# A change to a kernel

A Trainium2 kernel in raw Bass. Each change is traced through the code before it is run; then its result is given, and at the end why.

## The inputs

From the reference program:

~~~python
kernel_name = 'mk_flamingo_gated_d2_seqx_r4_91c05a'
~~~

The reference program's inputs, by name, type and shape:

~~~text
x: float32 [16, 256, 256]
ctx_1024: float32 [16, 256, 256]
g_xattn: float32 [2]
g_ffn: float32 [2]
L0_xattn_W_q: float32 [256, 1024]
L0_xattn_W_k: float32 [256, 64]
L0_xattn_W_v: float32 [256, 64]
L0_xattn_W_o: float32 [1024, 256]
L0_ffn_U1: float32 [256, 64]
L0_ffn_V1: float32 [64, 1024]
L0_ffn_b1: float32 [1024]
L0_ffn_U2: float32 [1024, 64]
L0_ffn_V2: float32 [64, 256]
L0_ffn_b2: float32 [256]
L1_xattn_Wq: float32 [256, 256]
L1_xattn_bq: float32 [256]
L1_xattn_Wk: float32 [256, 256]
L1_xattn_bk: float32 [256]
L1_xattn_Wv: float32 [256, 256]
L1_xattn_bv: float32 [256]
L1_ffn_w_gate: float32 [1024, 256]
L1_ffn_w_up: float32 [1024, 256]
L1_ffn_w_down: float32 [256, 1024]
~~~

## The kernel

This version passes the check below. Parts that the changes do not touch are left out, as marked.

~~~python
from contextlib import ExitStack
import concourse.bass as bass
from concourse import mybir
F32 = mybir.dt.float32
F32R = mybir.dt.float32r
BF16 = mybir.dt.bfloat16
ALU = mybir.AluOpType
ACT = mybir.ActivationFunctionType
AXX = mybir.AxisListType.X
P = 128
LN_EPS = 1e-5
CLIP = 1e-5
MASKED = -1e30
ROUND = 1.5 * 2.0**23
CREDIT = 64
def nth(n):
    return n + CREDIT
def flamingo(nc, x, ctx, g_xattn, g_ffn, Wq0, Wk0, Wv0, Wo0, U1, V1, b1, U2, V2, b2,
             Wq1, bq1, Wk1, bk1, Wv1, bv1, Wg, Wu, Wd, out):
    NB, SEQ, D = x.shape
    DK = Wk0.shape[1]
    PAIRS = Wq0.shape[1] // (2 * DK)
    FF = V1.shape[1]
    TB = SEQ // P
    KD = D // P
    KF = FF // P
    NT = NB * TB
    assert (SEQ, D, DK, PAIRS) == (256, 256, 64, 8) and NB % 2 == 0
    with ExitStack() as whole:
        def sb(name, shape, dt=F32, scope=whole):
            return scope.enter_context(nc.sbuf_tensor(name, shape, dt))
        def sem(name):
            return whole.enter_context(nc.semaphore(name))
        banks = whole.enter_context(nc.psum_tensor("banks", [P, 8, 512], F32))
        bank = [banks[:, i, :] for i in range(8)]
        x_all = sb("x_all", [P, NT, D])
        ident = sb("ident", [P, P])
        ident16 = sb("ident16", [P, P], BF16)
        gates = sb("gates", [P, 4])
        half = sb("half", [P, 4])
        credits = []
        pool_goes, dve_goes, sp_goes = sem("pool_goes"), sem("dve_goes"), sem("sp_goes")
        def counted(name):
            s = sem(name)
            credits.append(s)
            return s
        R = U1.shape[1]
# ... lines 48 to 52 left out
        V1H, V1L = (sb(n, [P, FF], F32R) for n in ("V1H", "V1L"))
# ... lines 54 to 75 left out
        def magnitudes(act, i, unused):
            act.wait_ge(w4_in[i], 16)
            act.activation(unused[:, :], raw[:, i, :], ACT.Abs, accum_out=part[:, i:i + 1]).then_inc(t_part, 1)
        CH = 512
        CT = CH // P
        NC = NT // CT
# ... lines 82 to 84 left out
        def tiles(c, j=0, n=CT):
            return x_all[:, bass.ds(c * CT + j, n), :]
        def chunk_stats(dve, c):
            dve.wait_ge(n_xn, nth(c))
            for t in range(CT):
                dve.bn_stats(fst6[:, t, :], x_all[:, c * CT + t, :])
            dve.drain()
            for t in range(CT):
                i = dve.bn_aggr(fmv[:, t, :], fst6[:, t, :])
            i.then_inc(n_stats, 1)
        def chunk_root(pool, c):
            pool.wait_ge(n_stats, nth(c + 1))
            pool.sem_inc(pool_goes, 1)
            pool.tensor_scalar(fve[:, :], fmv[:, :, 1], LN_EPS, 1.0, ALU.add, ALU.mult).then_inc(n_eps, 1)
            pool.wait_ge(n_eps, nth(c + 1))
            pool.tensor_tensor(frs[:, :], fve[:, :], half[:, 0:CT], ALU.pow).then_inc(n_rstd, 1)
        def chunk_normalise(dve, c):
            dve.wait_ge(n_rstd, nth(c + 1))
            dve.wait_ge(f_xT, nth(c))
            for t in range(CT):
                i = dve.tensor_scalar(fxn[:, t, :], x_all[:, c * CT + t, :], fmv[:, t, 0:1], frs[:, t:t + 1],
                                      ALU.subtract, ALU.mult)
# ... lines 107 to 117 left out
        def batch_stats(dve, b):
            dve.wait_ge(m_xn, nth(b))
            for t in range(TB):
                dve.bn_stats(mst6[:, t, :], x_all[:, b * TB + t, :])
            dve.drain()
            for t in range(TB):
                i = dve.bn_aggr(mmv[:, t, :], mst6[:, t, :])
            i.then_inc(m_stats, 1)
        def batch_normalise(pool, b):
            x_b = x_all[:, bass.ds(b * TB, TB), :]
            pool.wait_ge(m_stats, nth(b + 1))
            pool.sem_inc(pool_goes, 1)
            pool.tensor_scalar(mve[:, :], mmv[:, :, 1], LN_EPS, 1.0, ALU.add, ALU.mult).then_inc(m_eps, 1)
            pool.wait_ge(m_eps, nth(b + 1))
            pool.tensor_tensor(mrs[:, :], mve[:, :], half[:, 0:TB], ALU.pow).then_inc(m_rstd, 1)
            pool.tensor_tensor(mxc[:, :, :], x_b, mmv[:, :, 0:1].to_broadcast([P, TB, D]), ALU.subtract).then_inc(m_xc, 1)
# ... lines 134 to 137 left out
            pool.sem_inc(pool_goes, 1)
            pool.tensor_tensor(mxn[:, :, :], mxc[:, :, :], mrs[:, :].unsqueeze(2).to_broadcast([P, TB, D]),
                               ALU.mult).then_inc(m_xn, 1)
            pool.tensor_tensor(x_b, x_b, gbv[:, :].unsqueeze(1).to_broadcast([P, TB, D]),
                               ALU.add).then_inc(m_bias, 1)
# ... lines 143 to 156 left out
        V1R = raw[:, 2, KD * 2 * R:KD * 2 * R + FF]
        V2R = raw[:, 2, KD * 2 * R + FF:KD * 2 * R + FF + D]
# ... lines 159 to 168 left out
        def high_part(act, i):
            src, high, low, landed, n = splits[i]
            act.wait_ge(landed, n)
            act.activation(high, src, ACT.Copy).then_inc(w_high, 1)
# ... lines 173 to 178 left out
        stats_done, var_eps, rstd_done, xc_done, xn_done = (counted(n) for n in (
            "stats_done", "var_eps", "rstd_done", "xc_done", "xn_done"))
        xT_mm, xT_high, xT_low = counted("xT_mm"), counted("xT_high"), counted("xT_low")
        cT_mm, cT_high, cT_low = counted("cT_mm"), counted("cT_high"), counted("cT_low")
        kv_mm, kv_done, v_mm, v_done = (counted(n) for n in ("kv_mm", "kv_done", "v_mm", "v_done"))
        q_mm, q_done = counted("q_mm"), counted("q_done")
        s_mm, max_done, exp_done, inv_done, norm_done = (counted(n) for n in (
            "s_mm", "max_done", "exp_done", "inv_done", "norm_done"))
        s_odd = counted("s_odd")
        pT_mm, pT_even, pT_odd = counted("pT_mm"), counted("pT_even"), counted("pT_odd")
        pv_mm, o_high, o_low = counted("pv_mm"), counted("o_high"), counted("o_low")
        wo_mm, x_done = counted("wo_mm"), counted("x_done")
        first_credits = list(credits)
        credits.clear()
        n_stats, n_eps, n_rstd, n_xn, n_bias = (counted(n) for n in ("n_stats", "n_eps", "n_rstd", "n_xn", "n_bias"))
        f_xT, f_xTH, f_xTL = counted("f_xT"), counted("f_xTH"), counted("f_xTL")
        f_p, f_pH, f_pL = counted("f_p"), counted("f_pH"), counted("f_pL")
        f_h, f_gelu, f_q, f_qH, f_qL = (counted(n) for n in ("f_h", "f_gelu", "f_q", "f_qH", "f_qL"))
        f_v, f_res = counted("f_v"), counted("f_res")
        second_credits = list(credits)
        credits.clear()
        m_stats, m_eps, m_rstd, m_xc, m_xn, m_bias = (counted(n) for n in (
            "m_stats", "m_eps", "m_rstd", "m_xc", "m_xn", "m_bias"))
        a_xT, a_xTH, a_xTL = (counted(n) for n in ("a_xT", "a_xTH", "a_xTL"))
        a_q, a_qH, a_qL, a_v, a_vb, a_u = (counted(n) for n in ("a_q", "a_qH", "a_qL", "a_v", "a_vb", "a_u"))
        a_s, a_max, a_bias, a_exp, a_inv, a_pT, a_pTs, a_o, a_res = (counted(n) for n in (
            "a_s", "a_max", "a_bias", "a_exp", "a_inv", "a_pT", "a_pTs", "a_o", "a_res"))
        a_row = counted("a_row")
        c_in = [sem("c_in0"), sem("c_in1")]
# ... lines 208 to 216 stand in the diff
        z_hq, z_hT, z_hTs, z_d, z_res = (counted(n) for n in ("z_hq", "z_hT", "z_hTs", "z_d", "z_res"))
        later_credits = list(credits)
        def wq_view(w):
            return w.rearrange("(k p) n -> p k n", p=P)
        ctx_sb = sb("ctx_sb", [P, 2, TB, D], F32, p1)
        xc, xn = sb("xc", [P, TB, D], F32, p1), sb("xn", [P, TB, D], F32, p1)
# ... lines 223 to 232 left out
        negmax = sb("negmax", [P, 8, TB], F32, p1)
        rowsum = sb("rowsum", [P, 8, TB], F32, p1)
        rowinv = sb("rowinv", [P, 8, TB], F32, p1)
        BLK = 3 * P
        probs = sb("probs", [P, 8, BLK], F32, p1)
        probsT = sb("probsT", [P, 2, 2, BLK], F32, p1)
# ... lines 239 to 244 stand in the diff
        prep_bank, s_bank, pT_bank, o_bank, wo_bank = bank[0], bank[1:4], bank[4:6], bank[6], bank[7]
        xy_bank, p_bank, h_bank, qq_bank = bank[1:3], bank[3], (bank[0], bank[4], bank[5], bank[6]), bank[7]
        def inside(c0, k, n):
            return not isinstance(c0, int) or 0 <= c0 + k < n
        def last(b0, k, n):
            return isinstance(b0, int) and b0 + k == NB - n
# ... lines 251 to 253 left out
        SCALE = float(D) ** -0.5
# ... lines 255 to 273 left out
            return t[:, :].rearrange("p (k n) -> p k n", k=2)
        p3.close()
        p2.close()
        p4 = ExitStack()
        WgT, WuT = (sb(n, [P, KD, FF], BF16, p4) for n in ("WgT", "WuT"))
# ... lines 279 to 294 stand in the diff
        stored = [sem("stored0"), sem("stored1")]
        xq_bank, g_banks, u_banks, hT_banks, d_bank = bank[0], banks[:, 3:5, :], banks[:, 5:7, :], banks[:, 1:3, :], bank[7]
        HALF = KF * P
# ... lines 298 to 304 stand in the diff
        def of_x(t, n):
            return t[:, n % 2, 0:1]
        def of_h(t, n):
            return t[:, (n + 1) % 2, 1:2]
        def chunks(bank2):
            return bank2.rearrange("p h (k n) -> p (h k) n", n=P)
        p4.close()
# ... lines 312 to 338 left out
        with nc.Block() as block:
            @block.sync
            def _(sp):
                def load(b, par):
# ... lines 343 to 345 left out
                    sp.dma_start(x_all[:, bass.ds(b * TB, TB), :],
# ... lines 347 to 393 left out
                def store(b, half_, before):
                    sp.wait_ge(z_res, nth(b + 1))
                    sp.wait_ge(z_resd, nth(b + 1))
                    sp.sem_inc(sp_goes, 1)
                    if before is not None:
                        sp.wait_ge(stored[half_], before)
                    sp.dma_start(out_v[:, bass.ds(b * TB, TB), :], x_all[:, bass.ds(b * TB, TB), :]).then_inc(stored[half_], 16)
# ... lines 401 to 408 left out
            def _(pool):
                def root(b):
                    pool.wait_ge(stats_done, nth(b + 1))
                    pool.sem_inc(pool_goes, 1)
                    pool.tensor_scalar(vare[:, :], meanvar[:, :, 1], LN_EPS, 1.0, ALU.add, ALU.mult).then_inc(var_eps, 1)
                    pool.wait_ge(var_eps, nth(b + 1))
                    pool.tensor_tensor(rstd[:, :], vare[:, :], half[:, 0:TB], ALU.pow).then_inc(rstd_done, 1)
                def layernorm(b):
                    pool.wait_ge(rstd_done, nth(b + 1))
                    pool.wait_ge(xT_mm, nth(b))
                    pool.sem_inc(pool_goes, 1)
                    pool.tensor_tensor(xc[:, :, :], x_all[:, bass.ds(b * TB, TB), :],
                                       meanvar[:, :, 0:1].to_broadcast([P, TB, D]), ALU.subtract).then_inc(xc_done, 1)
                    pool.wait_ge(xc_done, nth(b + 1))
                    pool.tensor_tensor(xn[:, :, :], xc[:, :, :], rstd[:, :].unsqueeze(2).to_broadcast([P, TB, D]),
                                       ALU.mult).then_inc(xn_done, 1)
                def normalise(b0, p, pr):
                    pool.wait_ge(inv_done, nth((b0 * QB + p) * 2 + pr + 1))
                    pool.sem_inc(pool_goes, 1)
                    for h in range(2):
                        r = slot(p, pr, h)
                        pool.tensor_scalar(probs[:, r, 0:P], probs[:, r, 0:P], rowinv[:, r, 0:1], 1.0, ALU.mult, ALU.mult)
                        pool.tensor_scalar(probs[:, r, P:BLK], probs[:, r, P:BLK], rowinv[:, r, 1:2], 1.0,
                                           ALU.mult, ALU.mult).then_inc(norm_done, 1)
                def quantise(i, part_):
                    cols = slice(part_ % 2 * (KF * D // 2), (part_ % 2 + 1) * (KF * D // 2))
                    if part_ < 2:
                        pool.wait_ge(t_mean, 3)
                        pool.tensor_scalar(raw[:, i, cols], raw[:, i, cols], wscale[:, i:i + 1], ROUND, ALU.mult, ALU.add).then_inc(t_quant, 1)
                    else:
                        pool.wait_ge(t_quant, 4 * i + part_ - 1)
                        pool.tensor_scalar(ternary[i][:, cols], raw[:, i, cols], -ROUND, 1.0, ALU.add, ALU.mult).then_inc(t_quant, 1)
                def bias(c):
                    pool.wait_ge(biases_scaled, 2)
                    pool.wait_ge(n_xn, nth(c + 1))
                    pool.tensor_tensor(tiles(c), tiles(c), gb2[:, :].unsqueeze(1).to_broadcast([P, CT, D]),
                                       ALU.add).then_inc(n_bias, 1)
                def scale_biases():
                    pool.wait_ge(gates_done, 1)
                    pool.wait_ge(w2_in[3], 48)
                    pool.tensor_scalar(gb2[:, :], gb2[:, :], gates[:, 2:3], 1.0, ALU.mult, ALU.mult).then_inc(biases_scaled, 1)
                    pool.wait_ge(w3_in[3], 48)
                    pool.tensor_scalar(gbv[:, :], gbv[:, :], gates[:, 1:2], 1.0, ALU.mult, ALU.mult).then_inc(biases_scaled, 1)
                def step(b0, r):
                    if there(b0, r):
                        normalise(b0, r, 1)
                    if at(b0, r, NQ - 7):
                        for s in second_credits:
                            pool.sem_inc(s, CREDIT)
# ... lines 458 to 460 left out
                    if at(b0, r, NQ - 3):
                        bias(0)
# ... lines 463 to 471 left out
                pool.memset(ident[:, :], 0.0).then_inc(const_done, 1)
                pool.memset(mask[:, :], 0.0).then_inc(const_done, 1)
                pool.memset(half[:, :], -0.5).then_inc(const_done, 1)
                pool.wait_ge(const_done, 3)
                pool.affine_select(out=ident[:, :], in_=ident[:, :], compare_op=ALU.not_equal, fill=1.0,
# ... lines 477 to 480 left out
                for s in first_credits:
                    pool.sem_inc(s, CREDIT)
                root(0)
                layernorm(0)
                pool.tensor_copy(ident16[:, :], ident[:, :]).then_inc(const_bf16, 1)
# ... lines 486 to 488 left out
                bias(1)
                chunk_root(pool, 2)
                for c in range(NC):
                    if chunk(c + 1) and c > 0:
                        bias(c + 1)
                    if chunk(c + 3):
                        chunk_root(pool, c + 3)
                    if c == 0:
                        for s in later_credits:
                            pool.sem_inc(s, CREDIT)
# ... lines 499 to 504 stand in the diff
                        pool.wait_ge(a_row, nth(2 * (b + 3)))
# ... lines 506 to 513 stand in the diff
                        pool.sem_inc(pool_goes, 1)
                        pool.tensor_scalar(zxn[:, n % 4, :], zxn[:, n % 4, :], of_x(zsc2, n), ROUND, ALU.mult, ALU.add).then_inc(z_xq, 1)
# ... lines 516 to 548 stand in the diff
            def _(act):
                def xT(b, par):
                    act.wait_ge(xT_mm, nth(b + 1))
                    act.activation(xTH[:, par, :, :], prep_bank[:, :].rearrange("p (k n) -> p k n", k=KD), ACT.Copy).then_inc(xT_high, 1)
                def cT(b):
                    act.wait_ge(cT_mm, nth(b + 1))
                    if not isinstance(b, int) or b > 0:
                        act.wait_ge(c_kept, b * 32)
                    act.activation(cTH[:, :, :], prep_bank[:, :].rearrange("p (k n) -> p k n", k=KD), ACT.Copy).then_inc(cT_high, 1)
                def kv(b, par):
                    act.wait_ge(kv_mm, nth(b + 1))
                    for h in range(2):
                        act.activation(k_sb[h * DK:(h + 1) * DK, par, :], prep_bank[0:DK, 0:SEQ], ACT.Copy)
                    act.wait_ge(v_mm, nth(b))
                    act.activation(vT_sb[:, :], prep_bank[:, 0:SEQ], ACT.Copy).then_inc(kv_done, 1)
                def v(b, par):
                    act.wait_ge(v_mm, nth(b + 1))
                    act.activation(v_sb[:, par, :].rearrange("p (t n) -> p t n", t=TB),
                                   prep_bank[:, SEQ:2 * SEQ].rearrange("p (t n) -> p t n", t=TB)[:, :, DK:P], ACT.Copy).then_inc(v_done, 1)
                def q(b0, p):
# ... lines 569 to 571 left out
                    act.activation(q_sb[:, :, :], prep_bank[:, :].rearrange("p (a n) -> p a n", a=2), ACT.Copy,
                                   scale=DK ** -0.5).then_inc(q_done, 1)
                def exp(b0, p, pr, h):
# ... lines 575 to 577 left out
                    act.activation(probs[:, r, 0:P], probs[:, r, 0:P], ACT.Exp, bias=negmax[:, r, 0:1], scale=-1.0,
                                   accum_out=rowsum[:, r, 0:1])
                    act.activation(probs[:, r, P:BLK], probs[:, r, P:BLK], ACT.Exp, bias=negmax[:, r, 1:2], scale=-1.0,
                                   accum_out=rowsum[:, r, 1:2]).then_inc(exp_done, 1)
                def pT(b0, p, pr):
                    act.wait_ge(pT_mm, nth((b0 * QB + p) * 4 + 2 * pr + 2))
                    act.activation(probsT[:, pr, 1, :], pT_bank[1][:, 0:BLK], ACT.Copy).then_inc(pT_odd, 1)
                def o(b0, p):
                    act.wait_ge(pv_mm, nth(b0 * QB + p + 1))
                    act.activation(oH[:, :, :], o_bank[:, :].rearrange("p (a n) -> p a n", a=2), ACT.Copy).then_inc(o_high, 1)
                def gelu(c, f):
                    act.wait_ge(f_h, nth(KF * c + f + 1))
                    act.activation(fh[:, c % 2 * KF + f, :], h_bank[f % 4][:, :], ACT.Gelu_apprx_tanh, bias=b1T[:, f:f + 1]).then_inc(f_gelu, 1)
                def chunk_high(c):
                    act.wait_ge(f_xT, nth(c + 1))
                    for j in range(KD):
                        act.activation(fxH[:, j, :], xy_bank[j][:, :], ACT.Copy).then_inc(f_xTH, 1)
                def p_high(c):
                    act.wait_ge(f_p, nth(c + 1))
                    act.activation(fps[:, c % 2, :], p_bank[:, :], ACT.Copy).then_inc(f_pH, 1)
                def step(b0, r):
# ... lines 599 to 609 left out
                    if at(b0, r, NQ - 4):
                        act.wait_ge(u_T, 1)
                        act.activation(flat(wqT), prep_bank[:, :], ACT.Copy).then_inc(u_qT, 1)
                    if there(b0, r):
                        pT(b0, r, 0)
                    if at(b0, r, NQ - 1):
                        chunk_high(0)
                        act.wait_ge(u_mm, 1)
                        act.activation(flat(wqkH), prep_bank[:, :], ACT.Copy).then_inc(u_high, 1)
# ... lines 619 to 638 left out
                def x3(b, par):
                    act.wait_ge(a_xT, nth(b + 1))
                    act.activation(axH[:, par, :, :], halves(xT_b), ACT.Copy).then_inc(a_xTH, 1)
                def q3(b):
                    act.wait_ge(a_q, nth(b + 1))
                    for m in range(KD):
                        act.activation(aqH[:, m, :], q_b[:, m * SEQ:(m + 1) * SEQ], ACT.Identity, bias=keyT[:, m:m + 1]).then_inc(a_qH, 1)
                def exp3(b, par):
                    act.wait_ge(a_bias, nth(b + 1))
                    for t in range(TB):
                        act.activation(ap_[:, t, :], s_bank3[par][:, t * SEQ:(t + 1) * SEQ], ACT.Exp, bias=abias[:, t:t + 1],
                                       scale=SCALE, accum_out=asum[:, t:t + 1]).then_inc(a_exp, 1)
                def values3(b):
# ... lines 652 to 657 stand in the diff
                cT(0)
                xT(0, 0)
                high_part(act, WQ)
                act.wait_ge(gates_in, 32)
                act.activation(gates[:, :], gates[:, :], ACT.Tanh).then_inc(gates_done, 1)
                kv(0, 0)
# ... lines 664 to 667 left out
                for c in range(NC + 1):
# ... lines 669 to 679 left out
                    if chunk(c - 1):
                        act.wait_ge(f_q, nth(c))
                        act.activation(fqH[:, :], qq_bank[:, :], ACT.Copy).then_inc(f_qH, 1)
# ... lines 683 to 694 left out
                def half_weight(w):
                    act.wait_ge(t_turn, 2 * w + 1)
                    act.activation(flat(turned[w])[:, 0:HALF], turn_bank[2 * w][:, :].bitcast(BF16), ACT.Copy).then_inc(t_act, 1)
                def step4(i):
                    n = i + 2
                    if tile(n):
                        act.wait_ge(z_xT, nth(n + 1))
                        act.wait_ge(z_u, nth(n - 1))
                        act.activation(zxT[:, n % 2, :, :], xq_bank[:, 0:D].rearrange("p (k n) -> p k n", k=KD), ACT.Copy,
                                       bias=-ROUND).then_inc(z_xTs, 1)
                    n = i + 1
                    if tile(n):
                        act.wait_ge(z_h2, nth(n))
# ... lines 708 to 714 stand in the diff
                        act.activation(zhT[:, n % 2, :, :], chunks(hT_banks), ACT.Copy, bias=-ROUND).then_inc(z_hTs, 1)
# ... lines 716 to 728 stand in the diff
                        x3(b + 2, par)
                    if inside(b0, k + 1, NB):
                        q3(b + 1)
                    if inside(b0, k, NB):
                        act.wait_ge(a_pT, nth(b + 1))
                        act.activation(apT[:, :, :], halves(pT_b), ACT.Copy).then_inc(a_pTs, 1)
                    if last(b0, k, 3):
# ... lines 736 to 741 stand in the diff
                        half_weight(2)
                        step4(-2)
                    if inside(b0, k + 1, NB):
                        values3(b + 1)
                    if last(b0, k, 2):
                        act.activation(warm[:, :], gates[:, 0:1], ACT.Silu)
                        act.wait_ge(t_rnd, 1)
                loop3(act, step3)
                loop4(step4, -1)
            @block.vector
            def _(dve):
                def stats(b, par):
                    dve.wait_ge(x_in[par], 16 * (b // 2 + 1) if isinstance(b, int) else (b - par) * 8 + 16)
                    dve.wait_ge(xn_done, nth(b))
                    for t in range(TB):
                        dve.bn_stats(stats6[:, t, :], x_all[:, b * TB + t, :])
                    dve.drain()
                    for t in range(TB):
                        i = dve.bn_aggr(meanvar[:, t, :], stats6[:, t, :])
# ... lines 761 to 770 left out
                def rowmax(b0, p, pr):
                    u = b0 * QB + p
                    dve.wait_ge(s_mm, nth(u + 1))
                    for h in range(2):
                        r = slot(p, pr, h)
                        first, second = s_at[(pr, h)]
                        dve.wait_ge(pT_mm, nth((u - 2) * 4 + 2 * pr + h + 1))
                        dve.sem_inc(dve_goes, 1)
                        dve.tensor_tensor_reduce(probs[:, r, 0:P], first, mask[:, P:2 * P], -1.0, -MASKED * 10,
                                                 ALU.add, ALU.min, negmax[:, r, 0:1])
                        dve.tensor_tensor_reduce(probs[:, r, P:BLK], second, mask[:, :], -1.0, -MASKED * 10,
                                                 ALU.add, ALU.min, negmax[:, r, 1:2]).then_inc(max_done, 1)
# ... lines 783 to 791 left out
                def residual(b):
                    dve.wait_ge(wo_mm, nth((b + 1) * QB))
                    dve.scalar_tensor_tensor(out=x_all[:, bass.ds(b * TB, TB), :].rearrange("p t d -> p (t d)"),
                                             in0=wo_bank[:, :], scalar=gates[:, 0:1],
                                             in1=x_all[:, bass.ds(b * TB, TB), :].rearrange("p t d -> p (t d)"),
                                             op0=ALU.mult, op1=ALU.add).then_inc(x_done, 1)
                def add_chunk(c):
                    dve.wait_ge(n_bias, nth(c + 1))
                    for j in range(2):
                        dve.wait_ge(f_v, nth(2 * c + j + 1))
                        dve.scalar_tensor_tensor(out=tiles(c, 2 * j, 2).rearrange("p t d -> p (t d)"), in0=xy_bank[j][:, :],
                                                 scalar=gates[:, 2:3], in1=tiles(c, 2 * j, 2).rearrange("p t d -> p (t d)"),
                                                 op0=ALU.mult, op1=ALU.add).then_inc(f_res, 1)
                def means():
                    dve.wait_ge(t_total, 1)
                    dve.tensor_scalar(wmean[:, :], qq_bank[:, 0:3], 1.0 / (D * FF), CLIP, ALU.mult, ALU.max).then_inc(t_mean, 1)
                    dve.wait_ge(t_mean, 1)
                    dve.reciprocal(wscale[:, :], wmean[:, :]).then_inc(t_mean, 1)
                    dve.tensor_scalar(dmean[:, :], wmean[:, 2:3], gates[:, 3:4], None, ALU.mult).then_inc(t_mean, 1)
# ... lines 811 to 818 left out
                def step(b0, r):
# ... lines 820 to 853 left out
                    if at(b0, r, NQ - 3):
                        dve.wait_ge(w3_in[3], 48)
                        for j in range(KD):
                            i = dve.tensor_copy(bkB[:, j, :], bkT[:, j:j + 1].to_broadcast([P, P]))
# ... lines 858 to 875 left out
                def q_low3(b):
                    for m in range(KD):
                        dve.wait_ge(a_qH, nth(KD * b + KD))
                        dve.scalar_tensor_tensor(out=aqL[:, m, :], in0=q_b[:, m * SEQ:(m + 1) * SEQ], scalar=keyT[:, m:m + 1],
                                                 in1=aqH[:, m, :].bitcast(F32), op0=ALU.add, op1=ALU.subtract).then_inc(a_qL, 1)
                def x_low3(b, par):
                    low(a_xTH, b + 1, axL[:, par, :, :], halves(xT_b), axH[:, par, :, :], a_xTL)
                def maxima(b, par):
                    dve.wait_ge(a_s, nth(b + 1))
                    dve.tensor_reduce(aneg[:, :], halves(s_bank3[par]), AXX, ALU.max, negate=True).then_inc(a_max, 1)
# ... lines 886 to 889 left out
                    dve.scalar_tensor_tensor(out=abias[:, :], in0=anm[:, :], scalar=SCALE, in1=ausc[:, par, :],
                                             op0=ALU.mult, op1=ALU.add).then_inc(a_bias, 1)
                def row_products(b, par):
                    dve.wait_ge(m_xn, nth(b + 1))
                    dve.wait_ge(a_u, nth(TB * b))
                    for t in range(TB):
                        dve.scalar_tensor_tensor(out=adot[:, t, :], in0=mxn[:, t, :], scalar=1.0, in1=rowW[:, :], op0=ALU.mult,
                                                 op1=ALU.mult, accum_out=au[:, par, t:t + 1]).then_inc(a_u, 1)
                    dve.wait_ge(a_u, nth(TB * (b + 1)))
                    dve.tensor_scalar(au[:, par, :], au[:, par, :], rowC[:, 0:1], None, ALU.add).then_inc(a_row, 1)
                    dve.wait_ge(a_row, nth(2 * b + 1))
                    dve.tensor_scalar(ausc[:, par, :], au[:, par, :], SCALE, None, ALU.mult).then_inc(a_row, 1)
# ... lines 902 to 940 left out
                x_low3(1, 1)
                add_chunk(NC - 1)
                maxima(0, 0)
                row_products(2, 0)
                def half_weight(w):
# ... lines 946 to 977 stand in the diff
                        if x:
                            dve.wait_ge(z_max, nth(i + 5))
                            dve.wait_ge(z_deq, nth(i + 3))
                            dve.wait_ge(z_xq, nth(i + 3))
                        if h:
                            dve.wait_ge(z_h, nth(i + 2))
                            dve.wait_ge(z_rd, nth(i))
                            dve.wait_ge(z_hq, nth(i))
                        dve.tensor_scalar(zdq2[:, i % 2, cols], zmax2[:, cols], CLIP, 1.0 / QMAX, ALU.max, ALU.mult).then_inc(z_dq, 1)
                        dve.wait_ge(z_dq, nth(i + 5))
                        dve.reciprocal(zsc2[:, i % 2, cols], zdq2[:, i % 2, cols]).then_inc(z_sc, 1)
                def step3(b0, k):
# ... lines 990 to 1004 stand in the diff
                        dve.reciprocal(ainv[:, :], asum[:, :]).then_inc(a_inv, 1)
                    if inside(b0, k + 1, NB):
                        q_low3(b + 1)
                    if inside(b0, k + 2, NB):
                        x_low3(b + 2, par)
                    if inside(b0, k + 1, NB):
                        maxima(b + 1, 1 - par)
                    for i in range(3):
                        if last(b0, k, 6 - i):
                            dve.wait_ge(t_quant, 4 * i + 4)
                            dve.tensor_scalar(ternary[i][:, :], ternary[i][:, :], -1.0, 1.0, ALU.max, ALU.min).then_inc(t_clip, 1)
                    if inside(b0, k + 3, NB):
                        row_products(b + 3, 1 - par)
                    if last(b0, k, 3):
                        half_weight(0)
                        step4(-4)
                    if last(b0, k, 2):
                        half_weight(1)
                        step4(-3)
                        half_weight(2)
                    if last(b0, k, 1):
                        step4(-2)
                loop3(dve, step3)
                loop4(step4, -1)
            @block.tensor
            def _(pe):
                def turn(src, k):
                    for t in range(TB):
                        i = pe.transpose(prep_bank[:, k * SEQ + t * P:k * SEQ + (t + 1) * P], src[:, t, k * P:(k + 1) * P], ident[:, :])
# ... lines 1034 to 1055 left out
                def v(b):
                    pe.wait_ge(kv_done, nth(b + 1))
                    for t in range(TB):
                        i = pe.transpose(prep_bank[:, SEQ + t * P:SEQ + (t + 1) * P], vT_sb[:, t * P:(t + 1) * P], ident[:, :])
                    i.then_inc(v_mm, 1)
                def q(b0, p):
# ... lines 1062 to 1075 left out
                    for pr in range(2):
                        cols = slice((2 * j + pr) * P, (2 * j + pr + 1) * P)
# ... lines 1078 to 1084 left out
                def scores(b0, p):
# ... lines 1086 to 1091 left out
                    for even, odd in (((0, 0), (0, 1)), ((0, 1), (0, 0)), ((1, 0), (1, 1)), ((1, 1), (1, 0))):
                        for h, (pr, t) in enumerate((even, odd)):
                            rows = slice(h * DK, h * DK + DK)
                            if (pr, t, h) == (1, 1, 0):
                                pe.wait_ge(s_odd, nth(u + 1))
                            i = pe.matmul(s_at[(pr, h)][t], q_sb[rows, pr, t * P:(t + 1) * P],
                                          k_sb[rows, par, 0:(t + 1) * P], start=True, stop=True)
# ... lines 1099 to 1101 left out
                def pT(b0, p, pr):
                    u = b0 * QB + p
                    for h in range(2):
# ... lines 1105 to 1107 left out
                        for n, c in enumerate((0, P, 2 * P)):
                            i = pe.transpose(pT_bank[h][:, n * P:(n + 1) * P], probs[:, r, c:c + P], ident[:, :])
# ... lines 1110 to 1138 left out
                def turn_chunk(c):
# ... lines 1140 to 1145 left out
                    for j in range(KD):
                        for t in range(CT):
                            i = pe.transpose(xy_bank[j][:, t * P:(t + 1) * P], fxn[:, t, j * P:(j + 1) * P], ident[:, :])
# ... lines 1149 to 1160 left out
                def up1(c, f):
# ... lines 1162 to 1167 left out
                    cols = slice(f * P, (f + 1) * P)
                    pe.matmul(h_bank[f % 4][:, :], V1H[:, cols], fps[:, c % 2, :], start=True, stop=False)
                    pe.matmul(h_bank[f % 4][:, :], V1L[:, cols], fps[:, c % 2, :], start=False, stop=True).then_inc(f_h, 1)
                def down2(c):
# ... lines 1172 to 1178 left out
                    for f in range(KF):
                        rows = slice((f % 2) * R, (f % 2) * R + R)
# ... lines 1181 to 1196 left out
                def turn_weights(w):
                    pe.wait_ge(w3_in[w], 16)
                    for j in range(KD):
                        for m in range(KD):
                            i = pe.transpose(prep_bank[:, j * D + m * P:j * D + (m + 1) * P],
                                             w3R[w][:, m, j * P:(j + 1) * P], ident[:, :])
# ... lines 1203 to 1229 left out
                def keep_clock(n):
                    for _ in range(n):
                        pe.transpose(wo_bank[:, 0:P], ident[:, :], ident[:, :])
# ... lines 1233 to 1278 left out
                def turn3(dst, src):
                    for j in range(KD):
                        for t in range(TB):
                            i = pe.transpose(dst[:, j * SEQ + t * P:j * SEQ + (t + 1) * P], src[:, t, j * P:(j + 1) * P], ident[:, :])
# ... lines 1283 to 1344 left out
                def turn_half(i, half_):
                    for n in range(KF):
                        at = half_ * KF + n
                        rows, cols = (at % KF, at // KF) if i < 2 else (at % KD, at // KD)
                        c = rows * KD + cols if i < 2 else rows * KF + cols
# ... lines 1350 to 1358 left out
                def step4(i):
                    n = i + 1
                    if tile(n):
                        pe.wait_ge(z_xTs, nth(n + 1))
                        pe.wait_ge(z_silu, nth(n))
                        if n == 0:
                            pe.wait_ge(t_act, 3)
                            pe.wait_ge(t_dve, 1)
                            pe.wait_ge(a_vb, nth(NB))
                        wide(g_banks, n, WgT, z_g)
                    n = i + 2
                    if tile(n):
                        pe.wait_ge(z_xq, nth(n + 1))
                        pe.wait_ge(z_xTs, nth(n))
# ... lines 1373 to 1386 stand in the diff
                        pe.wait_ge(z_h2, nth(n))
# ... lines 1388 to 1394 stand in the diff
                        for j in range(KF):
                            m = pe.matmul(d_bank[:, 0:D], zhT[:, n % 2, j, :], WdT[:, j, :], start=(j == 0), stop=(j == KF - 1))
                        m.then_inc(z_d, 1)
                def step3(b0, k):
                    b, par = b0 + k, k % 2
                    nxt = 1 - par
                    if inside(b0, k + 2, NB):
# ... lines 1402 to 1404 left out
                    if last(b0, k, 3):
# ... lines 1406 to 1408 left out
                    if inside(b0, k + 1, NB):
# ... lines 1410 to 1412 left out
                    if last(b0, k, 2):
# ... lines 1414 to 1417 left out
                    if inside(b0, k, NB):
# ... lines 1419 to 1422 left out
                        for j in range(TB):
                            for t in range(TB):
                                i = pe.transpose(pT_b[:, j * SEQ + t * P:j * SEQ + (t + 1) * P], ap_[:, t, j * P:(j + 1) * P], ident[:, :])
                        i.then_inc(a_pT, 1)
                    if inside(b0, k + 1, NB):
# ... lines 1428 to 1430 left out
                    if inside(b0, k + 1, NB):
# ... lines 1432 to 1434 left out
                    if last(b0, k, 3):
                        pe.wait_ge(t_act, 1)
                        turn_half(0, 1)
                    if last(b0, k, 2):
# ... lines 1439 to 1442 left out
                        step4(-2)
                    if last(b0, k, 1):
                        step4(-1)
                    if inside(b0, k, NB):
                        pe.wait_ge(a_pTs, nth(b + 1))
                        pe.wait_ge(a_vb, nth(b + 1))
                        pe.wait_ge(a_res, nth(TB * b))
# ... lines 1450 to 1455 left out
                loop4(step4, 0)
# ... lines 1457 to 1475 left out
~~~

## The check

Each version is built for the chip and then run in the instruction-level simulator with its race detector on. The run must end, and the outputs must be finite and agree with the reference within bounds. A version can fail by a data race, a semaphore race, a deadlock, NaN or inf, wrong values, a read of memory that it has not written, or a refusal by the build. The simulator fills memory that was never written with NaN and refuses most reads of bytes that still belong to an earlier tile.

## Change 1, to the kernel above

~~~diff
--- before.py
+++ after.py
@@ -208,9 +208,9 @@
         c_kept = sem("c_kept")
         t_ones, t_part, t_total, t_mean, t_quant, t_clip, t_turn, t_act, t_dve, t_rnd = (sem(n) for n in (
             "t_ones", "t_part", "t_total", "t_mean", "t_quant", "t_clip", "t_turn", "t_act", "t_dve", "t_rnd"))
-        z_stats, z_eps, z_rstd, z_xn, z_max, z_dq, z_xq = (counted(n) for n in (
-            "z_stats", "z_eps", "z_rstd", "z_xn", "z_max", "z_dq", "z_xq"))
-        z_dq0, z_deq, z_h2, z_rd, z_nm, z_xm = (counted(n) for n in ("z_dq0", "z_deq", "z_h2", "z_rd", "z_nm", "z_xm"))
+        z_xn, z_max, z_dq, z_xq = (counted(n) for n in ("z_xn", "z_max", "z_dq", "z_xq"))
+        z_dq0, z_deq, z_h2, z_rd, z_xm = (counted(n) for n in ("z_dq0", "z_deq", "z_h2", "z_rd", "z_xm"))
+        r_mean, r_sq, r_eps, r_rstd = (counted(n) for n in ("r_mean", "r_sq", "r_eps", "r_rstd"))
         z_zd, z_sc, z_resd = counted("z_zd"), counted("z_sc"), counted("z_resd")
         z_xT, z_xTs, z_g, z_u, z_silu, z_h, z_hmax, z_hdq = (counted(n) for n in (
             "z_xT", "z_xTs", "z_g", "z_u", "z_silu", "z_h", "z_hmax", "z_hdq"))
@@ -239,6 +239,8 @@
         oH, oL = (sb(n, [P, 2, SEQ], F32R, p1) for n in ("oH", "oL"))
         p1.close()
         ternary = [sb(n, [P, KF * D], BF16) for n in ("wgQ", "wuQ", "wdQ")]
+        zsum, zmean, zsq, zvar, zrstd = (sb(n, [P, NT]) for n in ("zsum", "zmean", "zsq", "zvar", "zrstd"))
+        squares = sb("squares", [P, D])
         p2 = ExitStack()
         fh = sb("fh", [P, 2 * KF, CH], F32, p2)
         fqH, fqL = (sb(n, [P, CH], F32R, p2) for n in ("fqH", "fqL"))
@@ -279,16 +281,13 @@
         WdT = sb("WdT", [P, KF, D], BF16, p4)
         rnd = sb("rnd", [P, 1], F32, p4)
         warm = sb("warm", [P, 1], F32, p4)
-        zst6 = sb("zst6", [P, 6], F32, p4)
-        zmv = sb("zmv", [P, 2, 2], F32, p4)
-        zve, zrs, znm = (sb(n, [P, 1], F32, p4) for n in ("zve", "zrs", "znm"))
         zmax2 = sb("zmax2", [P, 2], F32, p4)
         zdq2, zsc2 = (sb(n, [P, 2, 2], F32, p4) for n in ("zdq2", "zsc2"))
         zdeq = sb("zdeq", [P, 3, 2], F32, p4)
         zrd = sb("zrd", [P, 4], F32, p4)
         zxn = sb("zxn", [P, 4, D], F32, p4)
         zxT = sb("zxT", [P, 2, KD, P], BF16, p4)
-        zg, zh = sb("zg", [P, 2, 512], F32, p4), sb("zh", [P, 2, FF], F32, p4)
+        zg, zh = sb("zg", [P, 2, 512], F32, p4), sb("zh", [P, 3, FF], F32, p4)
         zd = sb("zd", [P, 2, D], F32, p4)
         zhT = sb("zhT", [P, 2, KF, P], BF16, p4)
         QMAX = 127.0
@@ -298,7 +297,7 @@
         turned = (WgT, WuT, WdT)
         turn_bank = (bank[5], bank[5], bank[5], bank[6], bank[3], bank[5])
         def loop4(step, first):
-            for i in range(first, NT + 3):
+            for i in range(first, NT + 4):
                 step(i)
         def tile(n):
             return 0 <= n < NT
@@ -499,6 +498,15 @@
                     if 6 <= c <= 7:
                         batch_normalise(pool, c - 6)
                 batch_normalise(pool, 2)
+                groups = (0, NB // 2, NB - 2, NB - 1)
+                def row_scales(g):
+                    b, end = groups[g], (groups + (NB,))[g + 1]
+                    rows = slice(b * TB, end * TB)
+                    pool.wait_ge(r_sq, nth(TB * end))
+                    pool.sem_inc(pool_goes, 1)
+                    pool.tensor_scalar(zvar[:, rows], zsq[:, rows], 1.0 / D, LN_EPS, ALU.mult, ALU.add).then_inc(r_eps, 1)
+                    pool.wait_ge(r_eps, nth(g + 1))
+                    pool.tensor_tensor(zrstd[:, rows], zvar[:, rows], half[:, 0:1].to_broadcast([P, (end - b) * TB]), ALU.pow).then_inc(r_rstd, 1)
                 def step3(b0, k):
                     b = b0 + k
                     if b < 12:
@@ -506,8 +514,16 @@
                         quantise(b // 4, b % 4)
                     if inside(b0, k + 3, NB):
                         batch_normalise(pool, b + 3)
+                    if last(b0, k, 4):
+                        row_scales(0)
+                    if last(b0, k, 1):
+                        row_scales(1)
                 loop3(pool, step3)
                 def step4(i):
+                    if i == 1:
+                        row_scales(2)
+                    if i == 3:
+                        row_scales(3)
                     n = i + 3
                     if tile(n):
                         pool.wait_ge(z_sc, nth(n + 1))
@@ -516,33 +532,26 @@
                         pool.wait_ge(z_h2, nth(n - 2))
                         pool.sem_inc(pool_goes, 1)
                         pool.tensor_scalar(zdeq[:, n % 3, :], wmean[:, 0:2], of_x(zdq2, n), 1.0, ALU.mult, ALU.mult).then_inc(z_deq, 1)
+                    n = i - 4
+                    if tile(n) and n % 2 == 0:
+                        pool.wait_ge(z_zd, nth(n // 2 + 1))
+                        pool.sem_inc(pool_goes, 1)
+                        pool.tensor_tensor(x_all[:, n, :], x_all[:, n, :], zd[:, n // 2 % 2, :], ALU.add).then_inc(z_res, 1)
                     n = i + 5
                     if tile(n):
-                        pool.wait_ge(z_stats, nth(n + 1))
-                        pool.sem_inc(pool_goes, 1)
-                        pool.tensor_scalar(zve[:, :], zmv[:, n % 2, 1:2], LN_EPS, 1.0, ALU.add, ALU.mult).then_inc(z_eps, 1)
-                        pool.wait_ge(z_eps, nth(n + 1))
-                        pool.tensor_tensor(zrs[:, :], zve[:, :], half[:, 0:1], ALU.pow).then_inc(z_rstd, 1)
-                        pool.wait_ge(z_rstd, nth(n + 1))
+                        pool.wait_ge(r_rstd, nth(sum(n >= first_ * TB for first_ in groups)))
                         pool.wait_ge(z_xT, nth(n - 3))
                         pool.sem_inc(pool_goes, 1)
-                        pool.tensor_scalar(zxn[:, n % 4, :], x_all[:, n, :], zrs[:, 0:1], 0.0, ALU.mult, ALU.add).then_inc(z_xm, 1)
-                        pool.tensor_scalar(znm[:, :], zmv[:, n % 2, 0:1], zrs[:, 0:1], -1.0, ALU.mult, ALU.mult).then_inc(z_nm, 1)
+                        pool.tensor_scalar(zxn[:, n % 4, :], x_all[:, n, :], zmean[:, n:n + 1], 1.0, ALU.add, ALU.mult).then_inc(z_xm, 1)
                         pool.wait_ge(z_xm, nth(n + 1))
-                        pool.wait_ge(z_nm, nth(n + 1))
                         pool.sem_inc(pool_goes, 1)
-                        pool.tensor_scalar(zxn[:, n % 4, :], zxn[:, n % 4, :], znm[:, 0:1], 1.0, ALU.add, ALU.mult).then_inc(z_xn, 1)
+                        pool.tensor_scalar(zxn[:, n % 4, :], zxn[:, n % 4, :], zrstd[:, n:n + 1], 0.0, ALU.mult, ALU.add).then_inc(z_xn, 1)
                     n = i
                     if tile(n):
                         pool.wait_ge(z_dq, nth(n + 4))
                         pool.wait_ge((z_zd, z_resd)[n % 2], nth(n // 2 - 1))
                         pool.sem_inc(pool_goes, 1)
                         pool.tensor_scalar(zrd[:, n % 4:n % 4 + 1], of_h(zdq2, n), dmean[:, 0:1], 1.0, ALU.mult, ALU.mult).then_inc(z_rd, 1)
-                    n = i - 3
-                    if tile(n) and n % 2 == 0:
-                        pool.wait_ge(z_zd, nth(n // 2 + 1))
-                        pool.sem_inc(pool_goes, 1)
-                        pool.tensor_tensor(x_all[:, n, :], x_all[:, n, :], zd[:, n // 2 % 2, :], ALU.add).then_inc(z_res, 1)
                 pool.memset(rnd[:, :], ROUND).then_inc(t_rnd, 1)
                 loop4(step4, -5)
             @block.scalar
@@ -652,6 +661,16 @@
                     act.wait_ge(a_v, nth(b + 1))
                     act.wait_ge(a_o, nth(TB * b))
                     act.activation(av[:, :, :], halves(v_b), ACT.Identity, scale=gates[:, 1:2]).then_inc(a_vb, 1)
+                def row_squares(b):
+                    pair = slice(b * TB, (b + 1) * TB)
+                    act.wait_ge(a_res, nth(TB * (b + 1)))
+                    act.activation(zmean[:, pair], zsum[:, pair], ACT.Copy, scale=-1.0 / D).then_inc(r_mean, 1)
+                    act.wait_ge(r_mean, nth(b + 1))
+                    for t in range(TB):
+                        n = b * TB + t
+                        act.wait_ge(r_sq, nth(n))
+                        act.activation(squares[:, :], x_all[:, n, :], ACT.Square, bias=zmean[:, n:n + 1],
+                                       accum_out=zsq[:, n:n + 1]).then_inc(r_sq, 1)
                 act.dma_start(gates[:, 0:2], g_xattn.partition_broadcast(P)).then_inc(gates_in, 16)
                 act.dma_start(gates[:, 2:4], g_ffn.partition_broadcast(P)).then_inc(gates_in, 16)
                 high_part(act, WKV)
@@ -708,7 +727,7 @@
                         act.wait_ge(z_deq, nth(n + 1))
                         act.wait_ge(z_g, nth(n + 1))
                         act.activation(zg[:, :, :], g_banks, ACT.Silu, scale=zdeq[:, n % 3, 0:1]).then_inc(z_silu, 1)
-                    n = i - 1
+                    n = i - 2
                     if tile(n):
                         act.wait_ge(z_hT, nth(n + 1))
                         act.wait_ge(z_d, nth(n - 1))
@@ -716,13 +735,15 @@
                     n = i
                     if tile(n):
                         act.wait_ge(z_sc, nth(n + 4))
-                        act.activation(zh[:, n % 2, :], zh[:, n % 2, :], ACT.Identity, scale=of_h(zsc2, n), bias=rnd[:, 0:1]).then_inc(z_hq, 1)
-                    n = i - 2
+                        act.activation(zh[:, n % 3, :], zh[:, n % 3, :], ACT.Identity, scale=of_h(zsc2, n), bias=rnd[:, 0:1]).then_inc(z_hq, 1)
+                    n = i - 3
                     if tile(n) and n % 2 == 0:
                         act.wait_ge(z_rd, nth(n + 1))
                         act.wait_ge(z_d, nth(n + 1))
                         act.wait_ge(z_res, nth(n // 2 - 1))
                         act.activation(zd[:, n // 2 % 2, :], d_bank[:, 0:D], ACT.Identity, scale=zrd[:, n % 4:n % 4 + 1]).then_inc(z_zd, 1)
+                    if i == 1:
+                        row_squares(NB - 1)
                 def step3(b0, k):
                     b, par = b0 + k, k % 2
                     if inside(b0, k + 2, NB):
@@ -736,6 +757,8 @@
                         half_weight(0)
                     if last(b0, k, 2):
                         half_weight(1)
+                    if inside(b0, k, NB) and b >= 1:
+                        row_squares(b - 1)
                     if inside(b0, k + 1, NB):
                         exp3(b + 1, 1 - par)
                     if last(b0, k, 2):
@@ -946,32 +969,27 @@
                     dve.wait_ge(t_turn, 2 * w + 2)
                     dve.tensor_copy(flat(turned[w])[:, HALF:2 * HALF], turn_bank[2 * w + 1][:, :].bitcast(BF16)).then_inc(t_dve, 1)
                 def step4(i):
-                    n = i + 5
+                    n = i + 4
                     if tile(n):
-                        dve.wait_ge(z_nm, nth(n - 1))
-                        dve.wait_ge(z_stats, nth(n))
-                        dve.bn_stats(zst6[:, :], x_all[:, n, :])
-                        dve.drain()
-                        dve.bn_aggr(zmv[:, n % 2, :], zst6[:, :]).then_inc(z_stats, 1)
+                        dve.wait_ge(z_xn, nth(n + 1))
+                        dve.tensor_reduce(zmax2[:, 0:1], zxn[:, n % 4, :], AXX, ALU.max, apply_absolute_value=True).then_inc(z_max, 1)
+                    n = i + 1
+                    if tile(n):
+                        dve.wait_ge(z_hT, nth(n - 2))
+                        dve.wait_ge(z_u, nth(n + 1))
+                        dve.wait_ge(z_silu, nth(n + 1))
+                        dve.scalar_tensor_tensor(out=zh[:, n % 3, :].rearrange("p (h m) -> p h m", h=2), in0=u_banks,
+                                                 scalar=zdeq[:, n % 3, 1:2], in1=zg[:, :, :], op0=ALU.mult, op1=ALU.mult).then_inc(z_h2, 1)
                     n = i - 3
                     if tile(n) and n % 2 == 1:
                         dve.wait_ge(z_rd, nth(n + 1))
                         dve.wait_ge(z_d, nth(n + 1))
                         dve.scalar_tensor_tensor(out=x_all[:, n, :], in0=d_bank[:, 0:D], scalar=zrd[:, n % 4:n % 4 + 1],
                                                  in1=x_all[:, n, :], op0=ALU.mult, op1=ALU.add).then_inc(z_resd, 1)
-                    n = i + 4
-                    if tile(n):
-                        dve.wait_ge(z_xn, nth(n + 1))
-                        dve.tensor_reduce(zmax2[:, 0:1], zxn[:, n % 4, :], AXX, ALU.max, apply_absolute_value=True).then_inc(z_max, 1)
                     n = i + 1
                     if tile(n):
-                        dve.wait_ge(z_hT, nth(n - 1))
-                        dve.wait_ge(z_u, nth(n + 1))
-                        dve.wait_ge(z_silu, nth(n + 1))
-                        dve.scalar_tensor_tensor(out=zh[:, n % 2, :].rearrange("p (h m) -> p h m", h=2), in0=u_banks,
-                                                 scalar=zdeq[:, n % 3, 1:2], in1=zg[:, :, :], op0=ALU.mult, op1=ALU.mult).then_inc(z_h2, 1)
                         dve.wait_ge(z_h2, nth(n + 1))
-                        dve.tensor_reduce(zmax2[:, 1:2], zh[:, n % 2, :], AXX, ALU.max, apply_absolute_value=True).then_inc(z_h, 1)
+                        dve.tensor_reduce(zmax2[:, 1:2], zh[:, n % 3, :], AXX, ALU.max, apply_absolute_value=True).then_inc(z_h, 1)
                     x, h = tile(i + 4), tile(i + 1)
                     if x or h:
                         cols = slice(0 if x else 1, 2 if h else 1)
@@ -990,15 +1008,14 @@
                     b, par = b0 + k, k % 2
                     if inside(b0, k + 3, NB):
                         batch_stats(dve, b + 3)
-                    if last(b0, k, 3):
-                        step4(-5)
                     if inside(b0, k - 1, NB):
                         dve.wait_ge(m_bias, nth(b))
                         dve.wait_ge(a_o, nth(TB * b))
                         dve.wait_ge(a_inv, nth(b))
                         for t in range(TB):
                             dve.scalar_tensor_tensor(out=x_all[:, (b - 1) * TB + t, :], in0=o_b[:, t * D:(t + 1) * D], scalar=ainv[:, t:t + 1],
-                                                     in1=x_all[:, (b - 1) * TB + t, :], op0=ALU.mult, op1=ALU.add).then_inc(a_res, 1)
+                                                     in1=x_all[:, (b - 1) * TB + t, :], op0=ALU.mult, op1=ALU.add,
+                                                     accum_out=zsum[:, (b - 1) * TB + t:(b - 1) * TB + t + 1]).then_inc(a_res, 1)
                     if inside(b0, k, NB):
                         dve.wait_ge(a_exp, nth(TB * (b + 1)))
                         dve.wait_ge(a_res, nth(TB * b))
@@ -1373,14 +1390,14 @@
                         for j in range(KD):
                             m = pe.transpose(xq_bank[:, j * P:(j + 1) * P], zxn[:, n % 4, j * P:(j + 1) * P], ident[:, :])
                         m.then_inc(z_xT, 1)
-                    n = i - 1
+                    n = i - 2
                     if tile(n):
                         pe.wait_ge(z_hq, nth(n + 1))
                         pe.wait_ge(z_hTs, nth(n))
                         if n == 0:
                             pe.wait_ge(a_res, nth(TB * NB))
                         for j in range(KF):
-                            m = pe.transpose(hT_banks[:, j // 4, (j % 4) * P:(j % 4 + 1) * P], zh[:, n % 2, j * P:(j + 1) * P], ident[:, :])
+                            m = pe.transpose(hT_banks[:, j // 4, (j % 4) * P:(j % 4 + 1) * P], zh[:, n % 3, j * P:(j + 1) * P], ident[:, :])
                         m.then_inc(z_hT, 1)
                     n = i + 1
                     if tile(n):
@@ -1388,7 +1405,7 @@
                         if n == 0:
                             pe.wait_ge(t_dve, 3)
                         wide(u_banks, n, WuT, z_u)
-                    n = i - 2
+                    n = i - 3
                     if tile(n):
                         pe.wait_ge(z_hTs, nth(n + 1))
                         pe.wait_ge((z_resd, z_zd)[n % 2], nth((n + 1) // 2))
~~~

### Trace

1. Hunks, in order.
- Semaphores: z_stats, z_eps, z_rstd, z_nm go; r_mean, r_sq, r_eps, r_rstd come. The count is unchanged.
- New whole-scope SBUF: five [P, NT] rows and squares [P, D].
- p4: zst6, zmv, zve, zrs, znm go; zh grows from 2 to 3 slots.
- loop4 ends one trip later.
- Pool: row_scales(g) is new, called in step3 at last 4 and last 1, and in step4 at i == 1 and i == 3. The even residual moves to i - 4 and earlier in the step. The xn path uses zmean and zrstd.
- ScalarE: row_squares(b) is new, called in step3 for b-1 and in step4 at i == 1. hT copy moves to i - 2, zd to i - 3, zh indexes % 3.
- VectorE: step4 drops bn_stats and is reordered; step3 drops step4(-5) at last 3; the residual gains accum_out into zsum.
- TensorE: hT transposes at i - 2, zh % 3, down product at i - 3.

2. Credits. The four new r_ names pass through `counted` before `later_credits = list(credits)`, so Pool adds 64 to each at c == 0. `nth(n)` is n + 64, which matches. r_sq rises by one per tile, r_eps and r_rstd by one per group, r_mean by one per batch. The arithmetic of these is consistent.

3. Operand rules. `accum_out` on `scalar_tensor_tensor` is already used in `row_products` to a [P, 1] slice; zsum's slice has that form. Square with a [P, 1] bias and accum_out on ScalarE reads SBUF only, with bias as a pointer operand, which the Trainium skill's ScalarE page describes. Pool's pow operands are SBUF only. No PSUM operand reaches Pool: the moved residual reads x_all and zd. These close.

4. First reads of the new rows. zsum for batch b is written by the residual that increments a_res; `act.wait_ge(a_res, nth(TB * (b + 1)))` precedes the zmean copy. zmean is ordered by r_mean at b + 1 before Square reads it as bias. squares is reused per tile, and `act.wait_ge(r_sq, nth(n))` orders the reuse. zsq to zvar is ordered by `pool.wait_ge(r_sq, nth(TB * end))`, zvar to zrstd by r_eps at g + 1. All written before read, provided the waits can be met.

5. Space. zh adds FF floats and squares adds 1024 bytes; the total depends on omitted lines and cannot be formed. Nothing printed shows an overflow. squares and the rows sit on former p1 bytes, as ternary does, and are first written in phase 3, after phase 1 work.

6. zh with three slots. VectorE writes tile n after `z_hT` nth(n-2), meaning tiles through n-3 are transposed; slot n % 3 was last tile n-3. That closes. In trip i TensorE needs z_hq for n = i-2, done by ScalarE in trip i-2. TensorE's down product for i-3 waits z_hTs(i-2), which ScalarE's trip i-1 supplies. The shift is coherent.

7. Can the group waits be met? Take NB = 16 for numbers (c up to 7 is used, so NC is likely 8; the argument holds for any NB). groups = (0, 8, 14, 15). row_scales(0): end = 8, wait r_sq nth(16). ScalarE delivers this in row_squares(7), at its step b = 8. Pool asks at b = NB - 4 = 12. At that point its batch_normalise(15) is already issued, so nothing ScalarE needs is behind it. It closes.

8. row_scales(1): end = groups[2] = 14, wait r_sq nth(28), called at `last(b0, k, 1)`, b = 15, inside Pool's loop3. The 28th increment comes from row_squares(13), which ScalarE runs at its step b = 14 through `row_squares(b - 1)`. That starts with a_res nth(28). a_res 27 and 28 come from VectorE's residual for batch 13, run under `inside(b0, k - 1, NB)` at VectorE's step b = 14. Does VectorE reach step 14 without Pool?

9. VectorE at step b = 13 = NB - 3. The change removed step4(-5), but the later block is untouched: `if last(b0, k, 3): half_weight(0)` then `step4(-4)`. In the new step4(-4), n = i + 4 = 0, tile(0) is true, and the first statement is `dve.wait_ge(z_xn, nth(1))`, i.e. 65. Pool's credit gives 64. The one more comes from z_xn for tile 0, incremented only in Pool's step4 at n = i + 5 = 0, i = -5. That call is in `loop4(step4, -5)`, which stands after `loop3(pool, step3)`.

10. The cycle is therefore as follows. Pool at b = 15 waits for r_sq 28. ScalarE at b = 14 waits for a_res 28. VectorE, still at the end of b = 13, waits for z_xn 1. Pool can issue z_xn 1 only after row_scales(1). After step 13 VectorE has issued residuals of batches 0 to 12, so a_res stands at 26 above credit. ScalarE's row_squares(12) gives r_sq 26, two short of 28.

11. Could some other increment fill the counts? r_sq is incremented only in row_squares, and a_res in the printed text only in that residual. Its ScalarE call in step4 is for NB - 1 and comes later still. Could loop3's hidden body change the order? It runs the same step on each engine, and `last` ties each call to b = NB - n; an increasing b keeps the cycle. Before the change Pool's loop3 had no wait on a_res of late batches, so its step4(-5) could run while VectorE stood at b = 13. The new wait in Pool adds the edge that closes the loop.

12. Later groups, briefly. row_scales(2) at Pool i = 1 needs r_sq 30 from row_squares(14) at ScalarE step 15, and row_scales(3) at i = 3 needs row_squares(15) from ScalarE step4(1). Neither is reached.

13. Weighing. No race or illegal operand was found ahead of this point. The space total remains open, as does loop3's omitted text. The wait cycle at VectorE's step NB - 3 is certain on any schedule, since all three engines issue their own streams in order. The forecast is that the run stops in a deadlock, with Pool, ScalarE and VectorE waiting in a ring on r_sq, a_res and z_xn.

Verdict before the run: it deadlocks (chance of passing: 4 in 100).

### Result

The version deadlocked.

~~~text
DeadlockException: Deadlock detected!
simulate(): machine quiescent with 7 timeline(s) still parked — deadlock:
  Core 0: PL waits for ACT, ACT waits for DVE, DVE waits for PL.
  The program has branches, so an instruction said to be still to come may never run.
  Core 0: PL is stuck at I-1028 (EventSemaphore, just before kernel.py:507): r_sq (Sem234) is 90 and must be >= 92. ACT I-2688 (Activation, kernel.py:672) would add 1, but comes 2 instructions after I-2685, where ACT is stuck; 5 more instructions would add to it.
  Core 0: ACT is stuck at I-2685 (Activation, kernel.py:667): a_res (Sem209) is 90 and must be >= 92. DVE I-4693 (TensorScalarPtr, kernel.py:1016) would add 1, but comes 5 instructions after I-4683, where DVE is stuck; 5 more instructions would add to it.
  Core 0: DVE is stuck at I-4683 (TensorReduce, kernel.py:975): z_xn (Sem224) is 64 and must be >= 65. PL I-1039 (TensorScalarPtr, kernel.py:548) would add 1, but comes 7 instructions after I-1028, where PL is stuck; 31 more instructions would add to it.
  Core 0: SP is stuck at I-189 (EventSemaphore, just before kernel.py:399): z_res (Sem252) is 64 and must be >= 65. PL I-1172 (TensorTensor, kernel.py:539) would add 1, but comes 87 instructions after I-1028, where PL is stuck; 15 more instructions would add to it.
  Core 0: PE is stuck at I-8435 (EventSemaphore, just before kernel.py:1315): a_qL (Sem197) is 94 and must be >= 96. DVE I-4699 (TensorScalarPtr, kernel.py:902) would add 1, but comes 9 instructions after I-4683, where DVE is stuck; 1 more instruction would add to it.
~~~

## Trying a fix

Steps 8 to 10 found this ring. PL at line 507 has `r_sq` 90 and needs 92, group 1's `nth(28)` with NB = 16; ACT has `a_res` 90 of 92; DVE has `z_xn` 64 of 65. `row_scales(1)` must follow Pool's `step4(-5)`, yet precede tile 16's scale at i = 11.

~~~diff
--- before.py
+++ after.py
@@ -517,8 +517,8 @@
                     if last(b0, k, 4):
                         row_scales(0)
-                    if last(b0, k, 1):
-                        row_scales(1)
                 loop3(pool, step3)
                 def step4(i):
+                    if i == -1:
+                        row_scales(1)
                     if i == 1:
                         row_scales(2)
~~~

Pool now issues `z_xn` for tiles 0 to 3 before asking for `r_sq` 92, so VectorE can leave b = 13 and run batch 13's residual, and ScalarE can square it. The groups stay in order, at i = -1, 1 and 3, each before its first tile. No count changes. The waits of the shifted steps close by trip number; a race in left-out lines or in the overlaid space remains the main risk. Chance of passing: 85 in 100.

The patched version passed the check.

The run confirms that `row_scales(1)` at `i == -1` lets the ring drain and that the counts agree; the patched version was not run on a chip. The patch cures the fault and keeps all four groups. Pool still asks for group 1 well before tile 16's scale at i = 11, so its step -1 waits for `row_squares(13)` sooner than the data need. No other printed call needed moving, and the other hunks were not tested alone.

## Why change 1 failed

The deciding rule comes from the code and the message: an engine issues its own stream in order, and each increment that the ring needs lies behind another wait of the same ring. Before the change, Pool had no wait in its last loop3 step for work that VectorE does after b = 13, so `step4(-5)` could always be reached. A chip would hang too, since the skill pages give every engine its own instruction stream joined only by semaphores.

The trace in hindsight. Steps 8 to 10 decided it, and their counts hold once the credit of 64 is added. Step 7 took NB = 16 as an example; the 92 confirms it. Step 11's remark on the earlier kernel and its reading of loop3 rest partly on left-out lines.

The build and the runs settle the space doubt of step 5. The patched version keeps the zh slots, the row buffers, the four groups and the reordered steps, so the simulator accepts those.

To carry over. When a wait is added to an engine's stream, follow the increment it needs through every engine, and check that no engine on that path must first pass a wait for something that is issued only after the new wait. An early call of the next phase, made inside the loop, is one place where such a wait can stand.
